# A change to a kernel

A Trainium2 kernel in raw Bass. Each change is traced through the code before it is run; then its result is given, and at the end why.

## The inputs

From the reference program:

~~~python
kernel_name = 'mk_adaln_ffn_d1_seqx_r4_045ed9'
_drawn_inputs = setup_inputs
def setup_inputs(seed: int=0):
    np.random.seed(seed)
    _w = jnp.asarray
    def _rec_inputs():
        import jax
        import jax.numpy as jnp
        _rk = jax.random.key(seed)
        x = -1.394e-06 + 0.9999 * jax.random.normal(jax.random.fold_in(_rk, 1), (64, 64, 512), jnp.float32)
        _lenS = 64 - jax.random.randint(jax.random.fold_in(_rk, 7), (64,), 0, max(1, 64 // 4) + 1, jnp.int32)
        _lenS2 = 64 - jax.random.randint(jax.random.fold_in(_rk, 8), (64,), 0, max(1, 64 // 4) + 1, jnp.int32)
        cond_2048 = -0.00499425 + 1.0058 * jax.random.normal(jax.random.fold_in(_rk, 11), (64, 512), jnp.float32)
        return (x, cond_2048)
    x, cond_2048 = _rec_inputs()
    def _L0_cond_setup():
        import jax, jax.numpy as jnp
        import numpy as np
        B, T, D = (16, 128, 512)
        key = jax.random.key(seed)
        k0, k1, k2, k3 = jax.random.split(key, 4)
        scale = 1.0 / np.sqrt(D)
        return {'initial_state': jax.random.normal(k0, (B, D), jnp.float32), 'inputs': jax.random.normal(k1, (B, T, D), jnp.float32), 'W_ih': jax.random.normal(k2, (D, 3 * D), jnp.float32) * scale, 'W_hh': jax.random.normal(k3, (D, 3 * D), jnp.float32) * scale, 'b_ih': jnp.zeros((3 * D,), jnp.float32), 'b_hh': jnp.zeros((3 * D,), jnp.float32)}
    _L0_cond_all = _L0_cond_setup()
    _L0_cond_in = {k: v for k, v in _L0_cond_all.items() if k in ('W_ih', 'W_hh', 'b_ih', 'b_hh')}
    del _L0_cond_all
    def _L0_ffn_setup():
        import jax, jax.numpy as jnp
        import numpy as np
        EPS = 1e-07
        def per_token_quant_int8(x, eps=EPS):
            absmax = jnp.max(jnp.abs(x), axis=-1, keepdims=True)
            scale = jnp.maximum(absmax, eps) / 127.0
            q = jnp.clip(jnp.round(x / scale), -128, 127).astype(jnp.int8)
            return (q, scale)
        key = jax.random.key(seed)
        k1, k2, k3, k4 = jax.random.split(key, 4)
        B, S, IN, OUT = (4, 1024, 512, 512)
        x = jax.random.normal(k1, (B, S, IN), dtype=jnp.float32)
        weight = jax.random.randint(k2, (OUT, IN), -127, 128, dtype=jnp.int32).astype(jnp.int8)
        w_scale = jax.random.uniform(k3, (OUT, 1), dtype=jnp.float32) * 0.01 + 0.0001
        bias = jax.random.normal(k4, (OUT,), dtype=jnp.float32)
        return {'x': x, 'weight': weight, 'w_scale': w_scale, 'bias': bias}
    _L0_ffn_all = _L0_ffn_setup()
    _L0_ffn_in = {k: v for k, v in _L0_ffn_all.items() if k in ('weight', 'w_scale', 'bias')}
    del _L0_ffn_all
    return {'x': x, 'cond_2048': cond_2048, 'L0_cond_W_ih': _L0_cond_in['W_ih'], 'L0_cond_W_hh': _L0_cond_in['W_hh'], 'L0_cond_b_ih': _L0_cond_in['b_ih'], 'L0_cond_b_hh': _L0_cond_in['b_hh'], 'L0_ffn_weight': _L0_ffn_in['weight'], 'L0_ffn_w_scale': _L0_ffn_in['w_scale'], 'L0_ffn_bias': _L0_ffn_in['bias']}
def setup_inputs(seed=0):
    import zlib
    import numpy as np
    out = dict(_drawn_inputs(seed))
    spreads = {'L0_cond_b_ih': (0.0, 0.1), 'L0_cond_b_hh': (0.0, 0.1)}
    factors = {}
    for name, (base, spread) in spreads.items():
        noise = np.random.default_rng([zlib.crc32(name.encode()), seed]).standard_normal(out[name].shape)
        drawn = base * np.exp(spread * noise) if base else spread * noise
        out[name] = jnp.asarray(drawn.astype(out[name].dtype))
    for name, factor in factors.items():
        out[name] = (out[name] * factor).astype(out[name].dtype)
    return out
~~~

## The kernel

This version passes the check below. Parts that the changes do not touch are left out, as marked.

~~~python
from contextlib import ExitStack
import concourse.bass as bass
from concourse import mybir
def gru_int8_kernel(nc, x_cols, x, cond, W_ih, W_hh, b_ih, b_hh, weight_t, w_scale, ffn_bias, out):
    F32, F32R = mybir.dt.float32, mybir.dt.float32r
    BF16, F16 = mybir.dt.bfloat16, mybir.dt.float16
    I8, I32 = mybir.dt.int8, mybir.dt.int32
    ALU, ACT = mybir.AluOpType, mybir.ActivationFunctionType
    AXIS_X = mybir.AxisListType.X
    B, T, D = x.shape
    P = 128
    K = D // P
    HALF = D // 2
    G = 3 * D
    RZ = 2 * HALF
# ... lines 16 to 24 stand in the diff
    MAGIC = 1.5 * 2.0 ** 23
    ctx = ExitStack()
    with ctx:
        def sb(name, shape, dt=F32):
            return ctx.enter_context(nc.sbuf_tensor(name, shape, dt))
# ... lines 30 to 34 left out
        wih = sb("wih", [P, K, G])
# ... lines 36 to 39 left out
        bias_rzn = sb("bias_rzn", [P, 3 * HALF])
        bias_hh = sb("bias_hh", [P, 3 * HALF])
# ... lines 42 to 47 left out
        t_hi = sb("t_hi", [P, 4, 2, RZ], F32R)
        s_hi = sb("s_hi", [P, 4, 2, P], F32R)
        t_lo = sb("t_lo", [P, 4, 2, RZ], F32R)
        s_lo = sb("s_lo", [P, 4, 2, P], F32R)
        b11, b12 = wih[:, 0:2, 0:RZ], wih[:, 0:2, RZ:N0]
        b21, b22 = wih[:, 2:4, 0:RZ], wih[:, 2:4, RZ:N0]
        T1, T2, T3, T4 = range(4)
        t_raw = [b11, b22, wih[:, 0:2, N0:], b21]
        S1, S2, S3, S4 = range(4)
# ... lines 57 to 63 stand in the diff
        tail_y = wih[:, 1, 0:RZ].rearrange("p (i c) -> p i c", i=2)
        tail_rounded = wih[:, 2, 0:RZ].rearrange("p (i c) -> p i c", i=2)
        tail_clipped, tail_acc = wih[:, 3, 0:HALF], wih[:, 3, HALF:RZ]
        tail_scaled, wscale_half = wih[:, 0, N0:N0 + HALF], wih[:, 0, N0 + HALF:]
        fbias_half = wih[:, 1, N0:N0 + HALF]
        x_raw = sb("x_raw", [P, 2, K, P])
# ... lines 70 to 74 left out
        rz = sb("rz", [P, RZ])
# ... lines 76 to 96 left out
        ps_gi = [bank("ps_gi_rz0"), bank("ps_gi_rz1"), bank("ps_gi_n")]
# ... lines 98 to 107 left out
        biases_loaded, h0_loaded = sem("biases_loaded"), sem("h0_loaded")
# ... lines 109 to 112 left out
        biases_ready, ffn_w_ready = sem("biases_ready"), sem("ffn_w_ready")
        wih_hi_ready, wih_lo_ready = sem("wih_hi_ready"), sem("wih_lo_ready")
        x_loaded = [sem("x_loaded0"), sem("x_loaded1")]
        x0_loaded = [sem("x0_loaded0"), sem("x0_loaded1")]
        x0_hi_ready = sem("x0_hi_ready")
        x_hi_ready, x_lo_ready = sem("x_hi_ready"), sem("x_lo_ready")
# ... lines 119 to 142 left out
        t_ready, t_hi_ready, t_lo_ready = sem("t_ready"), sem("t_hi_ready"), sem("t_lo_ready")
        s_ready, s_hi_ready, s_lo_ready = sem("s_ready"), sem("s_hi_ready"), sem("s_lo_ready")
# ... lines 145 to 148 left out
        n1_done, n2_done = sem("n1_done"), sem("n2_done")
        p1_sum_ready = sem("p1_sum_ready")
        u2_ready, u2_step_ready = sem("u2_ready"), sem("u2_step_ready")
        u3_ready, v_ready = sem("u3_ready"), sem("v_ready")
        c11_taken, c12_taken, c21_taken, c22_taken = sem("c11_taken"), sem("c12_taken"), sem("c21_taken"), sem("c22_taken")
        n1_taken, n2_taken = sem("n1_taken"), sem("n2_taken")
        x_tok_loaded = [sem("x_tok_loaded0"), sem("x_tok_loaded1")]
        y_stored = [sem("y_stored0"), sem("y_stored1")]
        def wait(eng, semaphore, count):
            if not (isinstance(count, int) and count <= 0):
                eng.wait_ge(semaphore, count)
        LAST = PAIRS - 1
        WARM = 7
        def is_step(t, which):
# ... lines 163 to 171 stand in the diff
            return not isinstance(p, int) or 0 <= p < PAIRS
        def steps(eng, body):
            for trip in range(FILL):
                body(trip)
            with eng.Fori(FILL, TRIPS - 2) as trip:
                body(trip)
            for trip in range(TRIPS - 2, TRIPS):
# ... lines 179 to 181 left out
        def finish_y(eng, p, s):
            if is_pair(p):
# ... lines 184 to 187 left out
                eng.tensor_tensor(ffn16[:], acc_scaled[:], fbias_row[:], ALU.add).then_inc(ffn16_ready, 1)
# ... lines 189 to 191 left out
                eng.tensor_tensor(y_tok[:, s], x_tok[:, s], ffn16[:], ALU.add).then_inc(y_ready, 1)
        block = ctx.enter_context(nc.Block())
        @block.sync
        def _(sp):
            def load_x(p, s):
                if is_pair(p):
                    if isinstance(p, int) and p == 2:
                        sp.wait_ge(x0_lo_ready, 2)
                    else:
                        wait(sp, x_hi_ready, p - 2)
                        wait(sp, x_lo_ready, p - 2)
                    sp.dma_start(x_raw[:, s].rearrange("p k n -> p (k n)"),
                                 x_cols[bass.ds(p, 1)].rearrange("a p m -> (a p) m")
                                 ).then_inc(x_loaded[s], 16)
            def load_x_tok(p, s):
                if is_pair(p):
                    wait(sp, y_ready, p - 1)
# ... lines 209 to 211 left out
            def store_y(p, s):
                if is_pair(p):
                    sp.wait_ge(y_ready, p + 1)
# ... lines 215 to 221 left out
            for piece in range(3 * K):
                k, cols = piece // 3, slice((piece % 3) * RZ, (piece % 3 + 1) * RZ)
                sp.dma_start(wih[:, k, cols], W_ih[k * P:(k + 1) * P, cols]).then_inc(wih_loaded[piece], 16)
# ... lines 225 to 228 left out
            sp.wait_ge(wih_loaded[4], 16)
            for half in range(2):
                sp.dma_start(h[half * B:(half + 1) * B, 0], cond[:, half * HALF:(half + 1) * HALF]
                             ).then_inc(h0_loaded, 16)
            for vec, tile in ((b_ih, bias_rzn), (b_hh, bias_hh)):
                gates = vec.rearrange("(a g h c) -> h a g c", a=1, g=3, h=2)
                for half in range(2):
                    sp.dma_start(tile[half * B:(half + 1) * B].rearrange("p (g c) -> p g c", g=3),
                                 gates[half].broadcast_to([B, 3, HALF])).then_inc(biases_loaded, 16)
            for j in range(2):
                for k in (j, 2 + j):
                    sp.dma_start(whh[:, k, 0:N0], W_hh[k * P:(k + 1) * P, 0:N0]).then_inc(whh_rz_loaded[k], 16)
            for j in range(2):
# ... lines 242 to 254 stand in the diff
                        for half in range(2):
# ... lines 256 to 262 stand in the diff
                                     ).then_inc(halves_loaded, 16)
                        sp.dma_start(fbias_half[rows], ffn_bias[cols].rearrange("(a n) -> a n", a=1
                                                                                ).broadcast_to([B, HALF])
                                     ).then_inc(halves_loaded, 16)
                        for i in range(2):
                            sp.dma_start(tail_x[rows, i], x_steps[T - 2 + i, :, cols]).then_inc(tail_x_loaded, 16)
                if is_wino(trip):
                    load_x_tok(2 * trip - 1, 1)
                    load_x(2 * trip + 4, 0)
                    load_x(2 * trip + 5, 1)
                    store_y(2 * trip - 2, 0)
                    load_x_tok(2 * trip, 0)
                    store_y(2 * trip - 1, 1)
# ... lines 276 to 287 stand in the diff
                sp.wait_ge(semaphore, 1)
                for half in ((0, 1) if i == 0 else (0,)):
                    sp.dma_start(out_steps[T - 2 + i, :, half * HALF:(half + 1) * HALF], tail_y[HEADS[half], i]
                                 ).then_inc(tail_stored, 16)
            sp.wait_ge(last_y_ready, 1)
            sp.dma_start(out_steps[T - 4], y_tok[0:B, 0]).then_inc(tail_stored, 16)
            sp.wait_ge(y_stored[0], 32 * (PAIRS // 2 - 1))
            sp.wait_ge(y_stored[1], 32 * (PAIRS // 2 - 1))
            sp.wait_ge(tail_stored, 16 * 6)
        @block.gpsimd
        def _(pool):
# ... lines 299 to 301 left out
                               pattern=[[-1, P]], channel_multiplier=1).then_inc(ident_ready, 1)
            def split_x_lo(p, s):
                if is_pair(p):
# ... lines 305 to 327 stand in the diff
                wait(pool, p3_done, nth)
                a11, a12, a21, a22 = x_raw[:, 0, 0:2], x_raw[:, 0, 2:4], x_raw[:, 1, 0:2], x_raw[:, 1, 2:4]
                pool.tensor_tensor(s_raw[S3], a11, a21, ALU.subtract).then_inc(s_ready, 1)
                pool.tensor_tensor(s_raw[S1], a21, a22, ALU.add).then_inc(s_ready, 1)
                pool.wait_ge(s_ready, 4 * nth + 2)
                pool.tensor_tensor(s_raw[S2], s_raw[S1], a11, ALU.subtract).then_inc(s_ready, 1)
                pool.wait_ge(s_ready, 4 * nth + 3)
                pool.tensor_tensor(s_raw[S4], a12, s_raw[S2], ALU.subtract).then_inc(s_ready, 1)
            def split_s_lo(i, count):
# ... lines 337 to 362 stand in the diff
                    pool.wait_ge(rz_ready, t + 1)
                    pool.tensor_tensor(zh[:], rz[:, HALF:RZ], h[:, s % 2], ALU.mult).then_inc(zh_ready, 1)
                    pool.tensor_scalar(omz[:], rz[:, HALF:RZ], -1.0, 1.0, ALU.mult, ALU.add
                                       ).then_inc(omz_ready, 1)
                    if is_wino(trip):
                        wino_work(trip, s)
# ... lines 369 to 399 stand in the diff
            pool.wait_ge(tail_acc_ready, 1)
            pool.tensor_tensor(tail_scaled[:], tail_acc[:], wscale_half[:], ALU.mult).then_inc(tail_scaled_ready, 1)
            pool.wait_ge(tail_scaled_ready, 1)
            pool.tensor_tensor(tail_ffn16[:, 0], tail_scaled[:], fbias_half[:], ALU.add).then_inc(tail0_ffn16_ready, 1)
            pool.wait_ge(tail0_ffn16_ready, 1)
            pool.tensor_tensor(tail_y[:, 0], tail_x[:, 0], tail_ffn16[:, 0], ALU.add).then_inc(tail0_y_ready, 1)
# ... lines 406 to 408 left out
            pool.tensor_tensor(y_tok[:, 0], x_tok[:, 0], ffn16[:], ALU.add).then_inc(last_y_ready, 1)
        @block.scalar
        def _(act):
            def split_x_hi(p, s, nth=0):
                if is_pair(p):
                    if isinstance(p, int) and p <= PLAIN:
                        wait(act, gi_done[2], p - 1)
                    elif s == 0:
                        act.wait_ge(n1_done, (p - PLAIN) // 2 if isinstance(p, int) else nth)
                    else:
                        act.wait_ge(n2_done, nth + 1)
                    act.wait_ge(x_loaded[s], 8 * (p - s) + 16 * s)
                    act.activation(x_hi[:, s], x_raw[:, s], ACT.Copy).then_inc(x_hi_ready, 1)
            def copy_qT(i, bank_):
                act.wait_ge(tail_qT_done, i + 1)
                act.activation(tail_qT[:, i].rearrange("p j n -> p (j n)"), bank_[:, 0:HALF], ACT.Copy, bias=-MAGIC
                               ).then_inc(tail_qT_ready, 1)
            def copy_hT(t_next, slot):
                act.wait_ge(hT_done, t_next + 1)
                act.activation(hT[:, slot].rearrange("p k b -> p (k b)"), ps_hT[:, 0:2 * P], ACT.Copy
                               ).then_inc(hT_ready, 1)
            for piece in range(3 * K):
                k, cols = piece // 3, slice((piece % 3) * RZ, (piece % 3 + 1) * RZ)
                if piece in (0, 2):
                    part = slice(piece, piece + 2)
                    act.wait_ge(x0_loaded[piece // 2], 16)
                    act.activation(x_hi[:, 0, part], x_raw[:, 0, part], ACT.Copy).then_inc(x0_hi_ready, 1)
                act.wait_ge(wih_loaded[piece], 16)
# ... lines 437 to 457 stand in the diff
                    act.wait_ge(n_pre_ready, t + 1)
                    act.activation(gate, gate, ACT.Tanh).then_inc(n_ready, 1)
                    if s % 2 == 0 and is_pair(pair - 1):
                        if isinstance(trip, int) and pair == 1:
                            act.wait_ge(ones_ready, 1)
                        act.wait_ge(inv_ready, pair)
                        wait(act, inv_cols_done, pair - 1)
                        act.activation(inv_wide[:], ones[:], ACT.Copy, scale=inv[:]).then_inc(inv_wide_ready, 1)
                    if is_step(t, T - 1):
                        act.wait_ge(tail_ffn_done, 1)
                        act.activation(tail_acc[:], ps_gi[2][:, 0:HALF], ACT.Copy, scale=tail_scale[:, 0]
                                       ).then_inc(tail_acc_ready, 1)
                        act.wait_ge(tail_x_loaded, 64)
                        act.activation(ps_gi_d[:, HALF:], tail_x[:, 1], ACT.Copy).then_inc(tail_x1_ready, 1)
                        copy_qT(1, ps_hT)
                        act.wait_ge(tail1_y_ready, 1)
                        act.dma_start(out_steps[T - 1, :, HALF:], tail_y[HEADS[1], 1]).then_inc(tail_stored, 16)
                        act.wait_ge(last_y_ready, 1)
                        act.dma_start(out_steps[T - 3], y_tok[B:P, 0]).then_inc(tail_stored, 16)
                        continue
# ... lines 478 to 490 stand in the diff
            dve.memset(warm[:], 1.0).then_inc(warm_ready, 1)
            dve.memset(ones[:], 1.0).then_inc(ones_ready, 1)
            for piece in range(3 * K):
                k, cols = piece // 3, slice((piece % 3) * RZ, (piece % 3 + 1) * RZ)
                if piece in (0, 2):
                    part = slice(piece, piece + 2)
                    dve.wait_ge(x0_hi_ready, piece // 2 + 1)
                    dve.tensor_tensor(x_lo[:, 0, part], x_raw[:, 0, part], x_hi[:, 0, part].bitcast(F32), ALU.subtract
                                      ).then_inc(x0_lo_ready, 1)
                dve.wait_ge(wih_hi_ready, piece + 1)
                dve.tensor_tensor(wih_lo[:, k, cols], wih[:, k, cols], wih_hi[:, k, cols].bitcast(F32), ALU.subtract
                                  ).then_inc(wih_lo_ready, 1)
            dve.wait_ge(biases_ready, 1)
# ... lines 504 to 515 left out
            def take_n(bank_, ps, done, count, taken):
                dve.wait_ge(done, count)
                for t2 in range(2):
                    for half in range(2):
                        rows = slice(half * B, (half + 1) * B)
                        last = dve.tensor_tensor(gi[rows, ps, t2, RZ:], bank_[t2 * B:(t2 + 1) * B, half * HALF:(half + 1) * HALF],
                                                 bias_rzn[rows, RZ:], ALU.add)
                last.then_inc(taken, 1)
# ... lines 524 to 526 left out
            def take_c11(nth):
                dve.wait_ge(p2_done, nth + 1)
                for t2 in range(2):
                    last = take_rz(ps_gi[0], p1_sum, 0, 0, t2)
                last.then_inc(c11_taken, 1)
            def take_c12(nth):
                dve.wait_ge(p3_done, nth + 1)
                dve.wait_ge(v_ready, nth + 1)
                for t2 in range(2):
                    last = take_rz(ps_gi[1], v, 1, 0, t2)
                last.then_inc(c12_taken, 1)
            def take_c21(nth):
                dve.wait_ge(p4_done, nth + 1)
                dve.wait_ge(u3_ready, nth + 1)
                for t2 in range(2):
                    last = take_rz(ps_gi[0], u3, 0, 1, t2)
                last.then_inc(c21_taken, 1)
            def take_c22(nth):
                dve.wait_ge(v_ready, nth + 1)
                for t2 in range(2):
                    last = take_rz(ps_gi_d, v, 1, 1, t2)
                last.then_inc(c22_taken, 1)
            def take_p1(nth):
                dve.wait_ge(p1_done, nth + 1)
                dve.wait_ge(tok_biases_ready, 1)
                dve.tensor_tensor(p1_sum, ps_gi[0][:], bias_first, ALU.add).then_inc(p1_sum_ready, 1)
            def make_u2(nth):
                dve.wait_ge(p6_done, nth + 1)
                dve.wait_ge(p1_sum_ready, nth + 1)
                dve.tensor_tensor(u2, ps_gi[1][:], p1_sum, ALU.add).then_inc(u2_ready, 1)
            def make_u3(nth):
                dve.wait_ge(p7_done, nth + 1)
                dve.wait_ge(u2_step_ready, nth + 1)
                dve.tensor_tensor(u3, ps_gi_d[:], u2, ALU.add).then_inc(u3_ready, 1)
            def make_v(nth):
# ... lines 562 to 592 stand in the diff
                    own, other = slice(t2 * B, (t2 + 1) * B), slice((1 - t2) * B, (2 - t2) * B)
                    dve.wait_ge(h_ready, u + 1)
# ... lines 595 to 600 left out
                    dve.tensor_scalar(scale[own, ps], absmax[own], absmax_other[own], 1.0 / QMAX, ALU.max, ALU.mult
                                      ).then_inc(scale_ready, 1)
            def invert(p, ps, rows, u, nth):
                if is_pair(p):
                    dve.wait_ge(scale_ready, u + 1)
                    wait(dve, inv_wide_ready, nth)
                    dve.reciprocal(inv[rows], scale[rows, ps]).then_inc(inv_ready, 1)
            def tail_step(i):
                buf = (T - 1 + i) % 2
                dve.wait_ge(h_ready, T - 1 + i)
# ... lines 611 to 623 left out
                if i == 1:
                    dve.wait_ge(rz_ready, T)
# ... lines 626 to 659 left out
            def body(trip):
                for s in range(BODY):
                    t = BODY * trip + s
                    pair, ps, t2 = 2 * trip + s // 2, s // 2, s % 2
# ... lines 664 to 678 left out
                    elif is_step(t, T - 1):
# ... lines 680 to 682 left out
                    elif t2 == 0:
                        take_gi(pair + 1, 1 - ps, 0)
                        quantize(pair - 2, ps, t)
                    else:
                        take_gi(pair + 1, 1 - ps, 1)
                        take_gi(pair + 1, 1 - ps, 2)
                        scale_acc(pair - 2, ps)
                    dve.wait_ge(rz_done, t + 1)
                    if not after_wino(trip):
# ... lines 692 to 702 stand in the diff
                        row_max(t - 1, s % 2, 1 - t2, 1 - ps if t2 == 0 else ps)
                    dve.wait_ge(n_done, t + 1)
                    dve.tensor_tensor(gate, ps_n[:, 0:HALF], bias_hn[:], ALU.add
                                      ).then_inc(hn_b_ready, 1)
                    dve.wait_ge(hn_b_ready, t + 1)
                    dve.wait_ge(rz_ready, t + 1)
# ... lines 709 to 715 stand in the diff
                        dve.wait_ge(gi_used[2], gi_count(pair, 2))
                    dve.tensor_tensor(gate, gate, gi[:, ps, t2, RZ:], ALU.add
                                      ).then_inc(n_pre_ready, 1)
                    if t2 == 0:
                        invert(pair - 1, 1 - ps, slice(0, P), t - 1, pair - 1)
# ... lines 721 to 725 left out
                    dve.tensor_tensor(h[:, (s + 1) % 2], gate, zh[:], ALU.add).then_inc(h_ready, 1)
                    if isinstance(t, int) and t == 1:
# ... lines 728 to 737 left out
            dve.tensor_tensor(ffn16[:], ps_ffn[:], fbias_row[:], ALU.add).then_inc(last_ffn16_ready, 1)
# ... lines 739 to 743 left out
            dve.tensor_tensor(tail_ffn16[:, 1], ps_rz[:, 0:HALF], fbias_half[:], ALU.add).then_inc(tail1_ffn16_ready, 1)
            dve.wait_ge(tail1_ffn16_ready, 1)
            dve.wait_ge(tail_x1_ready, 1)
            dve.tensor_tensor(tail_y[:, 1], ps_gi_d[:, HALF:], tail_ffn16[:, 1], ALU.add).then_inc(tail1_y_ready, 1)
        @block.tensor
        def _(pe):
            PARTS = ((x_hi, wih_hi), (x_lo, wih_hi), (x_hi, wih_lo))
            def gi_matmuls(p, ps, i, k_range):
                if not is_pair(p):
# ... lines 753 to 759 stand in the diff
                cols = slice(i * RZ, (i + 1) * RZ)
                for k in k_range:
                    for part, (xs, ws) in enumerate(PARTS):
                        last = pe.matmul(gi_bank(p, i)[:], xs[:, ps, k], ws[:, k, cols],
                                         start=(k == 0 and part == 0), stop=(k == K - 1 and part == 2))
                if k_range[-1] == K - 1:
                    last.then_inc(gi_done[i], 1)
# ... lines 767 to 787 left out
            def transpose_inv(p):
                if is_pair(p):
                    pe.wait_ge(inv_wide_ready, p + 1)
                    pe.transpose(inv_cols, inv_wide[:], ident[:]).then_inc(inv_cols_done, 1)
            def ffn_products(p):
                if is_pair(p):
                    pe.wait_ge(q_ready, p + 1)
                    wait(pe, acc_scaled_ready, p)
                    for i, (j, kh, k) in enumerate(chunks):
                        last = pe.matmul(ps_ffn[:], q[:, 2 * j + kh], ffn_w[:, k], start=(i == 0), stop=(i == K - 1))
                    last.then_inc(ffn_done, 1)
# ... lines 799 to 813 left out
            def late_fill(t):
# ... lines 815 to 834 left out
                elif t == T - 2:
                    ffn_products(LAST - 2)
                    pe.wait_ge(gi_used[0], PLAIN + 2)
# ... lines 838 to 840 left out
                else:
                    pe.wait_ge(gi_used[1], PLAIN + 2)
                    transpose_tail_q(0, ps_gi[1])
                    ffn_products(LAST - 1)
                    pe.wait_ge(gi_used[2], PLAIN + 1)
                    tail_products(0, ps_gi[2])
                    keep_clock(4)
            def later_fill(t):
# ... lines 849 to 856 left out
                elif t == T - 3:
                    gi_matmuls(LAST, 1, 2, range(K - 1, K))
# ... lines 859 to 864 left out
            def by_w(bank_, a, c, k, col, first, final):
                cols = slice(col * RZ, (col + 1) * RZ)
                return product(bank_, x_hi[:, a, c], x_lo[:, a, c], wih_hi[:, k, cols], wih_lo[:, k, cols], first, final)
            def by_t(bank_, a_hi, a_lo, i, c, first, final):
                return product(bank_, a_hi, a_lo, t_hi[:, i, c], t_lo[:, i, c], first, final)
# ... lines 870 to 876 stand in the diff
                last = by_w(ps_gi[0], 0, c, c, 0, c == 0, c == 1)
                if c == 1:
# ... lines 879 to 936 stand in the diff
                for c in range(K):
                    last = by_w(ps_gi[2], 1, c, c, 2, c == 0, c == K - 1)
                last.then_inc(n2_done, 1)
            def wino_fill(trip, s):
                if s == 0:
                    ffn_products(2 * trip - 2)
# ... lines 943 to 980 left out
            for piece in range(3 * K):
# ... lines 982 to 986 left out
                if piece > 0:
                    pe.wait_ge(wih_lo_ready, piece)
                    first_gi(piece - 1, 2)
            pe.wait_ge(wih_lo_ready, 3 * K)
            first_gi(3 * K - 1, 2)
            pe.wait_ge(ident_ready, 1)
            pe.wait_ge(h0_loaded, 32)
# ... lines 994 to 1000 stand in the diff
                    pair, ps, t2 = 2 * trip + s // 2, s // 2, s % 2
                    pe.wait_ge(hT_ready, t + 1)
                    h_products(s, isinstance(t, int) and t == 0)
                    if is_wino(trip):
                        wino_fill(trip, s)
# ... lines 1006 to 1027 stand in the diff
                    transpose_h(t + 1, (s + 1) % 2)
                    if is_wino(trip):
# ... lines 1030 to 1043 stand in the diff
            transpose_tail_q(1, ps_hT)
            keep_clock(3)
            pe.wait_ge(tail_rounded_ready, 2)
            tail_products(1, ps_rz)
def kernel(x, cond_2048, L0_cond_W_ih, L0_cond_W_hh, L0_cond_b_ih, L0_cond_b_hh,
# ... lines 1049 to 1055 left out
    weight_t = np.ascontiguousarray(np.asarray(L0_ffn_weight).T).view(np.int32)
# ... lines 1057 to 1073 left out
~~~

## The check

Each version is built for the chip and then run in the instruction-level simulator with its race detector on. The run must end, and the outputs must be finite and agree with the reference within bounds. A version can fail by a data race, a semaphore race, a deadlock, NaN or inf, wrong values, a read of memory that it has not written, or a refusal by the build. The simulator fills memory that was never written with NaN and refuses most reads of bytes that still belong to an earlier tile.

## Change 1, to the kernel above

~~~diff
--- before.py
+++ after.py
@@ -16,9 +16,9 @@
     PAIRS = T // 2
     BODY = 4
     TRIPS = T // BODY
-    FILL = 3
-    W_FIRST, W_LAST = 2, TRIPS - 3
-    PLAIN = 2 * W_FIRST + 2
+    FILL = 2
+    W_LAST = TRIPS - 3
+    PLAIN = 2
     RING = BODY
     N0 = 2 * RZ
     EPS, QMAX = 1e-7, 127.0
@@ -57,7 +57,7 @@
         s_raw = [wih[:, i // 2, RZ + (i % 2) * HALF:RZ + (i % 2 + 1) * HALF].rearrange("p (c n) -> p c n", c=2)
                  for i in range(4)]
         bias_first, bias_step = wih[:, 0, N0:], wih[:, 1, N0:]
-        p1_sum = wih[:, 2, RZ:N0]
+        p1_sum = sb("p1_sum", [P, RZ])[:]
         u2, u2_step = wih[:, 2, N0:], wih[:, 3, N0:]
         u3, v = u2, u2_step
         tail_x = wih[:, 0, 0:RZ].rearrange("p (i c) -> p i c", i=2)
@@ -163,9 +163,9 @@
             return isinstance(t, int) and t == which
         HEADS = [slice(0, B), slice(B, P)]
         def is_wino(trip):
-            return not isinstance(trip, int) or W_FIRST <= trip <= W_LAST
+            return not isinstance(trip, int) or trip <= W_LAST
         def after_wino(trip):
-            return not isinstance(trip, int) or W_FIRST < trip <= W_LAST + 1
+            return not isinstance(trip, int) or 0 < trip <= W_LAST + 1
         def gi_count(p, i):
             return p + 1 if p < PLAIN else p - (LAST - 1) + PLAIN + (1 if i < 2 else 0)
         def is_pair(p):
@@ -242,13 +242,14 @@
                 for k in (j, 2 + j):
                     sp.dma_start(whh[:, k, N0:], W_hh[k * P:(k + 1) * P, N0:]).then_inc(whh_n_loaded[k], 16)
             load_x(2, 0)
+            load_x(3, 1)
             sp.dma_start(ffn_w8[:], weight_t.rearrange("(k p) n -> p k n", p=P)).then_inc(w8_loaded, 16)
             sp.dma_start(wscale_row[:], w_scale.rearrange("n a -> a n").broadcast_to([P, D])
                          ).then_inc(ffn_consts_loaded, 16)
             sp.dma_start(fbias_row[:], ffn_bias.rearrange("(a n) -> a n", a=1).broadcast_to([P, D])
                          ).then_inc(ffn_consts_loaded, 16)
             def body(trip):
-                if isinstance(trip, int) and trip == 1:
+                if isinstance(trip, int) and trip == 0:
                     sp.wait_ge(t_lo_ready, 1)
                     for vec, tiles in ((b_ih, (bias_first, bias_step)), (b_hh, (u2, u2_step))):
                         gates = vec.rearrange("(a g h c) -> h a g c", a=1, g=3, h=2)
@@ -256,7 +257,7 @@
                             sp.dma_start(tiles[half].rearrange("p (g c) -> p g c", g=2),
                                          gates[half][:, 0:2].broadcast_to([P, 2, HALF])).then_inc(tok_biases_loaded, 16)
                 if isinstance(trip, int) and trip == W_LAST + 1:
-                    sp.wait_ge(n1_done, W_LAST - W_FIRST + 1)
+                    sp.wait_ge(n1_done, W_LAST + 1)
                     for half, rows in enumerate(HEADS):
                         cols = slice(half * HALF, (half + 1) * HALF)
                         sp.dma_start(wscale_half[rows], w_scale[cols].rearrange("n a -> a n").broadcast_to([B, HALF])
@@ -276,12 +277,7 @@
                     return
                 for s in range(2):
                     pair = 2 * trip + s
-                    if trip < W_FIRST and pair > 0:
-                        load_x(pair + 2, s)
                     load_x_tok(pair - 1, 1 - s)
-                    if pair == 2 * W_FIRST - 1:
-                        load_x(PLAIN, 0)
-                        load_x(PLAIN + 1, 1)
                     store_y(pair - 2, s)
             steps(sp, body)
             for i, semaphore in enumerate((tail0_y_ready, tail1_y_ready)):
@@ -305,23 +301,25 @@
                     pool.wait_ge(x_hi_ready, p)
                     pool.tensor_tensor(x_lo[:, s], x_raw[:, s], x_hi[:, s].bitcast(F32), ALU.subtract
                                        ).then_inc(x_lo_ready, 1)
-            split_x_lo(1, 1)
-            pool.wait_ge(biases_loaded, 64)
-            pool.tensor_tensor(bias_rzn[:, 0:RZ], bias_rzn[:, 0:RZ], bias_hh[:, 0:RZ], ALU.add
-                               ).then_inc(biases_ready, 1)
-            pool.wait_ge(h0_loaded, 32)
             def make_t(i):
                 a, b = ((b12, b11), (b22, b11), (b22, b12), (b21, b22))[i]
                 pool.tensor_tensor(t_raw[i], a, b, ALU.subtract).then_inc(t_ready, 1)
-            def split_t_lo(i, nth):
-                pool.wait_ge(t_hi_ready, nth + 1)
-                pool.tensor_tensor(t_lo[:, i], t_raw[i], t_hi[:, i].bitcast(F32), ALU.subtract).then_inc(t_lo_ready, 1)
             def add_tok_biases():
                 pool.wait_ge(tok_biases_loaded, 64)
                 pool.tensor_tensor(bias_first, bias_first, u2, ALU.add).then_inc(tok_bias_sums, 1)
                 pool.tensor_tensor(bias_step, bias_step, u2_step, ALU.add).then_inc(tok_bias_sums, 1)
                 pool.wait_ge(tok_bias_sums, 2)
                 pool.tensor_tensor(bias_step, bias_step, bias_first, ALU.subtract).then_inc(tok_biases_ready, 1)
+            split_x_lo(1, 1)
+            pool.wait_ge(wih_lo_ready, 3 * K)
+            make_t(T3)
+            pool.wait_ge(biases_loaded, 64)
+            pool.tensor_tensor(bias_rzn[:, 0:RZ], bias_rzn[:, 0:RZ], bias_hh[:, 0:RZ], ALU.add
+                               ).then_inc(biases_ready, 1)
+            make_t(T1)
+            pool.wait_ge(t_ready, 2)
+            make_t(T2)
+            pool.wait_ge(h0_loaded, 32)
             def make_s(p, nth):
                 pool.wait_ge(x_loaded[0], 8 * p)
                 pool.wait_ge(x_loaded[1], 8 * p + 16)
@@ -337,26 +335,32 @@
                 pool.wait_ge(s_hi_ready, count)
                 pool.tensor_tensor(s_lo[:, i], s_raw[i], s_hi[:, i].bitcast(F32), ALU.subtract).then_inc(s_lo_ready, 1)
             def wino_work(trip, s):
-                nth = trip - W_FIRST
                 if s == 0:
                     split_x_lo(2 * trip + 2, 0)
-                    split_s_lo(S3, 4 * nth + 4)
-                    split_s_lo(S2, 4 * nth + 4)
+                    if isinstance(trip, int) and trip == 0:
+                        make_s(PLAIN, 0)
+                    split_s_lo(S3, 4 * trip + 4)
+                    split_s_lo(S2, 4 * trip + 4)
                 elif s == 1:
+                    if isinstance(trip, int) and trip == 0:
+                        add_tok_biases()
                     split_x_lo(2 * trip + 3, 1)
-                    split_s_lo(S1, 4 * nth + 4)
+                    split_s_lo(S1, 4 * trip + 4)
                 elif s == 2:
-                    split_s_lo(S4, 4 * nth + 4)
+                    split_s_lo(S4, 4 * trip + 4)
+                    if isinstance(trip, int) and trip == 0:
+                        pool.wait_ge(t_ready, 3)
+                        make_t(T4)
                     finish_y(pool, 2 * trip - 2, 0)
                 else:
                     finish_y(pool, 2 * trip - 1, 1)
-                    make_s(2 * trip + 4, nth + 1)
+                    make_s(2 * trip + 4, trip + 1)
             def body(trip):
                 for s in range(BODY):
                     t = BODY * trip + s
                     pair, ps = 2 * trip + s // 2, s // 2
                     if is_wino(trip) and s == 2:
-                        pool.wait_ge(u2_ready, trip - W_FIRST + 1)
+                        pool.wait_ge(u2_ready, trip + 1)
                         pool.wait_ge(tok_biases_ready, 1)
                         pool.tensor_tensor(u2_step, u2, bias_step, ALU.add).then_inc(u2_step_ready, 1)
                     wait(pool, h_ready, t)
@@ -369,31 +373,8 @@
                         continue
                     if trip == W_LAST + 1 and s < 2:
                         split_x_lo(2 * trip + 2 + s, s)
-                    if trip < W_FIRST and s % 2 == 0:
-                        split_x_lo(pair + 2, ps)
                     if s % 2 == 1:
                         finish_y(pool, pair - 2, ps)
-                    if t == 0:
-                        make_t(T3)
-                    elif t == 1:
-                        make_t(T1)
-                    elif t == 2:
-                        pool.wait_ge(t_ready, 2)
-                        make_t(T2)
-                    elif t == 3:
-                        pool.wait_ge(t_ready, 3)
-                        make_t(T4)
-                        split_t_lo(T3, 0)
-                    elif t == 4:
-                        split_t_lo(T1, 1)
-                    elif t == 5:
-                        split_t_lo(T2, 2)
-                    elif t == 6:
-                        split_t_lo(T4, 3)
-                        add_tok_biases()
-                    elif t == 7:
-                        pool.wait_ge(t_lo_ready, 4)
-                        make_s(PLAIN, 0)
             steps(pool, body)
             pool.wait_ge(halves_loaded, 64)
             pool.wait_ge(tail_x_loaded, 64)
@@ -437,21 +418,28 @@
                 act.activation(wih_hi[:, k, cols], wih[:, k, cols], ACT.Copy).then_inc(wih_hi_ready, 1)
                 if piece == 8:
                     split_x_hi(1, 1)
+            def split_t_hi(i, count):
+                act.wait_ge(t_ready, count)
+                act.activation(t_hi[:, i], t_raw[i], ACT.Copy).then_inc(t_hi_ready, 1)
+            def split_s_hi(nth):
+                for i, count in ((S3, 1), (S1, 2), (S2, 3), (S4, 4)):
+                    act.wait_ge(s_ready, 4 * nth + count)
+                    act.activation(s_hi[:, i], s_raw[i], ACT.Copy).then_inc(s_hi_ready, 1)
             copy_hT(0, 0)
+            split_t_hi(T3, 1)
+            split_t_hi(T1, 2)
+            split_t_hi(T2, 3)
             def body(trip):
                 for s in range(BODY):
                     t = BODY * trip + s
                     pair = 2 * trip + s // 2
-                    if is_wino(trip) or trip == W_LAST + 1:
-                        if s < 2:
-                            split_x_hi(2 * trip + 2 + s, s, trip - W_FIRST)
-                        if s == 0 and is_wino(trip):
-                            for i, count in ((S3, 1), (S1, 2), (S2, 3), (S4, 4)):
-                                act.wait_ge(s_ready, 4 * (trip - W_FIRST) + count)
-                                act.activation(s_hi[:, i], s_raw[i], ACT.Copy).then_inc(s_hi_ready, 1)
+                    if s < 2 and not is_step(t, 0) and (is_wino(trip) or trip == W_LAST + 1):
+                        split_x_hi(2 * trip + 2 + s, s, trip)
+                    if s == 0 and not is_step(t, 0) and is_wino(trip):
+                        split_s_hi(trip)
                     act.wait_ge(rz_pre_ready, t + 1)
                     act.activation(rz[:], ps_rz[:], ACT.Sigmoid).then_inc(rz_ready, 1)
-                    if isinstance(t, int) and t == 0:
+                    if is_step(t, 0):
                         split_x_hi(2, 0)
                     if is_step(t, T - 1):
                         copy_qT(0, ps_gi[1])
@@ -478,13 +466,10 @@
                     if s % 2 == 0:
                         wait(act, scaled_ready, pair - 1)
                     copy_hT(t + 1, (s + 1) % RING)
-                    if isinstance(trip, int) and trip < W_FIRST:
-                        if s % 2 == 0 and t > 0:
-                            split_x_hi(pair + 2, s // 2)
-                        if 1 <= t <= 4:
-                            act.wait_ge(t_ready, t)
-                            act.activation(t_hi[:, (T3, T1, T2, T4)[t - 1]], t_raw[(T3, T1, T2, T4)[t - 1]], ACT.Copy
-                                           ).then_inc(t_hi_ready, 1)
+                    if is_step(t, 0):
+                        split_s_hi(0)
+                    elif is_step(t, 2):
+                        split_t_hi(T4, 4)
             steps(act, body)
         @block.vector
         def _(dve):
@@ -562,31 +547,40 @@
                 dve.wait_ge(p5_done, nth + 1)
                 dve.wait_ge(u2_step_ready, nth + 1)
                 dve.tensor_tensor(v, ps_gi[2][:], u2_step, ALU.add).then_inc(v_ready, 1)
+            def split_t_lo(i, count):
+                dve.wait_ge(t_hi_ready, count)
+                dve.tensor_tensor(t_lo[:, i], t_raw[i], t_hi[:, i].bitcast(F32), ALU.subtract).then_inc(t_lo_ready, 1)
             def wino_begin(trip, s):
-                nth = trip - W_FIRST
                 if s == 0:
                     if after_wino(trip):
-                        make_v(nth - 1)
-                        take_c12(nth - 1)
-                        take_c21(nth - 1)
+                        make_v(trip - 1)
+                        take_c12(trip - 1)
+                        take_c21(trip - 1)
                     else:
                         take_gi(PLAIN - 1, 1, 0)
+                        split_t_lo(T3, 1)
                     quantize(2 * trip - 2, 0, BODY * trip)
                 elif s == 1:
                     if not after_wino(trip):
                         take_gi(PLAIN - 1, 1, 1)
-                    take_n(ps_gi[2], 1, n2_done, nth + 1, n2_taken)
+                    take_n(ps_gi[2], 1, n2_done, trip + 1, n2_taken)
                     if after_wino(trip):
-                        take_c22(nth - 1)
+                        take_c22(trip - 1)
+                    else:
+                        split_t_lo(T2, 3)
                     scale_acc(2 * trip - 2, 0)
                 elif s == 2:
-                    take_p1(nth)
-                    make_u2(nth)
+                    take_p1(trip)
+                    make_u2(trip)
                     quantize(2 * trip - 1, 1, BODY * trip + 2)
-                    make_u3(nth)
+                    make_u3(trip)
+                    if isinstance(trip, int) and trip == 0:
+                        split_t_lo(T1, 2)
                 else:
-                    take_n(ps_gi[1], 0, n1_done, nth + 1, n1_taken)
-                    take_c11(nth)
+                    take_n(ps_gi[1], 0, n1_done, trip + 1, n1_taken)
+                    take_c11(trip)
+                    if isinstance(trip, int) and trip == 0:
+                        split_t_lo(T4, 4)
                     scale_acc(2 * trip - 1, 1)
             def row_max(u, buf, t2, ps):
                 if not isinstance(u, int) or u >= 0:
@@ -692,11 +686,11 @@
                         dve.wait_ge(gi_used[0], gi_count(pair, 0))
                         dve.wait_ge(gi_used[1], gi_count(pair, 1))
                     elif ps == 0:
-                        dve.wait_ge(c11_taken, trip - W_FIRST)
-                        dve.wait_ge(c12_taken, trip - W_FIRST)
+                        dve.wait_ge(c11_taken, trip)
+                        dve.wait_ge(c12_taken, trip)
                     else:
-                        dve.wait_ge(c21_taken, trip - W_FIRST)
-                        dve.wait_ge(c22_taken, trip - W_FIRST)
+                        dve.wait_ge(c21_taken, trip)
+                        dve.wait_ge(c22_taken, trip)
                     dve.tensor_tensor(ps_rz[:], ps_rz[:], gi[:, ps, t2, 0:RZ], ALU.add
                                       ).then_inc(rz_pre_ready, 1)
                     if not is_step(t, T - 1):
@@ -709,7 +703,7 @@
                     dve.tensor_tensor(gate, gate, rz[:, 0:HALF], ALU.mult).then_inc(r_hn_ready, 1)
                     dve.wait_ge(r_hn_ready, t + 1)
                     if after_wino(trip):
-                        dve.wait_ge(n1_taken if ps == 0 else n2_taken, trip - W_FIRST + ps)
+                        dve.wait_ge(n1_taken if ps == 0 else n2_taken, trip + ps)
                     elif isinstance(trip, int) and pair == PLAIN - 1:
                         dve.wait_ge(n2_taken, 1)
                     else:
@@ -753,7 +747,7 @@
                     return
                 if k_range[0] == 0:
                     if p == LAST - 1:
-                        pe.wait_ge((c21_taken, c12_taken, n2_taken)[i], W_LAST - W_FIRST + 1 + (i == 2))
+                        pe.wait_ge((c21_taken, c12_taken, n2_taken)[i], W_LAST + 1 + (i == 2))
                     elif gi_bank(p, i) is ps_gi[i]:
                         wait(pe, gi_used[i], gi_count(p, i) - 1)
                     pe.wait_ge(x_lo_ready, p)
@@ -870,7 +864,7 @@
             def p1(trip, c):
                 if c == 0:
                     if after_wino(trip):
-                        pe.wait_ge(c21_taken, trip - W_FIRST)
+                        pe.wait_ge(c21_taken, trip)
                     else:
                         pe.wait_ge(gi_used[0], PLAIN)
                     pe.wait_ge(x_lo_ready, 2 * trip + 2)
@@ -879,58 +873,62 @@
                     last.then_inc(p1_done, 1)
             def p2(trip, c):
                 if c == 0:
-                    pe.wait_ge(p1_sum_ready, trip - W_FIRST + 1)
+                    pe.wait_ge(p1_sum_ready, trip + 1)
                 last = by_w(ps_gi[0], 0, 2 + c, 2 + c, 0, c == 0, c == 1)
                 if c == 1:
                     last.then_inc(p2_done, 1)
             def p6(trip, c):
                 if c == 0:
                     if after_wino(trip):
-                        pe.wait_ge(c12_taken, trip - W_FIRST)
+                        pe.wait_ge(c12_taken, trip)
                     else:
                         pe.wait_ge(gi_used[1], PLAIN)
-                        pe.wait_ge(t_lo_ready, 4)
-                    pe.wait_ge(s_lo_ready, 4 * (trip - W_FIRST) + 2)
+                        pe.wait_ge(t_lo_ready, 2)
+                    pe.wait_ge(s_lo_ready, 4 * trip + 2)
                 last = by_t(ps_gi[1], s_hi[:, S2, c], s_lo[:, S2, c], T2, c, c == 0, c == 1)
                 if c == 1:
                     last.then_inc(p6_done, 1)
             def p7(trip, c):
                 if c == 0 and after_wino(trip):
-                    pe.wait_ge(c22_taken, trip - W_FIRST)
+                    pe.wait_ge(c22_taken, trip)
                 last = by_t(ps_gi_d, s_hi[:, S3, c], s_lo[:, S3, c], T3, c, c == 0, c == 1)
                 if c == 1:
                     last.then_inc(p7_done, 1)
             def p4(trip, c):
                 if c == 0:
-                    pe.wait_ge(c11_taken, trip - W_FIRST + 1)
+                    pe.wait_ge(c11_taken, trip + 1)
                     pe.wait_ge(x_lo_ready, 2 * trip + 3)
+                    if not after_wino(trip):
+                        pe.wait_ge(t_lo_ready, 4)
                 last = by_t(ps_gi[0], x_hi[:, 1, 2 + c], x_lo[:, 1, 2 + c], T4, c, c == 0, c == 1)
                 if c == 1:
                     last.then_inc(p4_done, 1)
             def p5(trip, c):
                 if c == 0:
-                    pe.wait_ge(n2_taken, trip - W_FIRST + 1)
-                    pe.wait_ge(s_lo_ready, 4 * (trip - W_FIRST) + 3)
+                    pe.wait_ge(n2_taken, trip + 1)
+                    pe.wait_ge(s_lo_ready, 4 * trip + 3)
+                    if not after_wino(trip):
+                        pe.wait_ge(t_lo_ready, 3)
                 last = by_t(ps_gi[2], s_hi[:, S1, c], s_lo[:, S1, c], T1, c, c == 0, c == 1)
                 if c == 1:
                     last.then_inc(p5_done, 1)
             def p3(trip, c):
                 if c == 0:
-                    pe.wait_ge(n1_taken, trip - W_FIRST + 1)
-                    pe.wait_ge(s_lo_ready, 4 * (trip - W_FIRST) + 4)
+                    pe.wait_ge(n1_taken, trip + 1)
+                    pe.wait_ge(s_lo_ready, 4 * trip + 4)
                 last = product(ps_gi[1], s_hi[:, S4, c], s_lo[:, S4, c], wih_hi[:, 2 + c, RZ:N0], wih_lo[:, 2 + c, RZ:N0],
                                c == 0, c == 1)
                 if c == 1:
                     last.then_inc(p3_done, 1)
             def n1(trip, c):
                 if c == 0:
-                    pe.wait_ge(u2_ready, trip - W_FIRST + 1)
+                    pe.wait_ge(u2_ready, trip + 1)
                 last = by_w(ps_gi[1], 0, c, c, 2, c == 0, c == K - 1)
                 if c == K - 1:
                     last.then_inc(n1_done, 1)
             def n2(trip):
                 if after_wino(trip):
-                    pe.wait_ge(v_ready, trip - W_FIRST)
+                    pe.wait_ge(v_ready, trip)
                 else:
                     pe.wait_ge(gi_used[2], PLAIN - 1)
                     pe.wait_ge(x_lo_ready, PLAIN - 1)
@@ -994,7 +992,6 @@
             transpose_h(0, 0)
             gi_matmuls(1, 1, 0, range(K))
             gi_matmuls(1, 1, 1, range(K))
-            gi_matmuls(1, 1, 2, range(1))
             def body(trip):
                 for s in range(BODY):
                     t = BODY * trip + s
@@ -1006,22 +1003,8 @@
                     elif is_step(t, T - 8):
                         ffn_products(pair - 2)
                         n2(trip)
-                    elif isinstance(t, int) and t == 0:
-                        gi_matmuls(1, 1, 2, range(1, K))
-                        gi_matmuls(2, 0, 0, range(1))
-                    elif isinstance(t, int) and t == 1:
-                        gi_matmuls(2, 0, 0, range(2, K))
-                        gi_matmuls(2, 0, 1, range(K - 2))
-                    elif isinstance(t, int) and t > T - 8:
+                    else:
                         late_fill(t)
-                    elif t2 == 0:
-                        ffn_products(pair - 2)
-                        gi_matmuls(pair + 1, 1 - ps, 1, range(K - 1, K))
-                        gi_matmuls(pair + 1, 1 - ps, 2, range(K - 1))
-                    else:
-                        transpose_inv(pair - 1)
-                        gi_matmuls(pair + 2, ps, 0, range(K))
-                        gi_matmuls(pair + 2, ps, 1, range(K - 2))
                     if is_step(t, T - 1):
                         continue
                     pe.wait_ge(h_ready, t + 1)
@@ -1030,14 +1013,8 @@
                         wino_rest(trip, s)
                     elif is_step(t, T - 8):
                         gi_matmuls(LAST - 1, 0, 0, range(1))
-                    elif isinstance(t, int) and t == 0:
-                        gi_matmuls(2, 0, 0, range(1, 2))
-                    elif isinstance(t, int) and t > T - 8:
+                    else:
                         later_fill(t)
-                    elif t2 == 0:
-                        gi_matmuls(pair + 1, 1 - ps, 2, range(K - 1, K))
-                    else:
-                        gi_matmuls(pair + 2, ps, 1, range(K - 2, K if t == BODY * W_FIRST - 1 else K - 1))
             steps(pe, body)
             keep_clock(12)
             pe.wait_ge(hT_ready, T)
~~~

### Trace

1. Hunks in order.
- Constants: FILL 3→2, W_FIRST removed (effectively 0), PLAIN 6→2. Here T=64, TRIPS=16, W_LAST=13, HALF=256, RZ=512.
- `p1_sum` leaves `wih[:, 2, RZ:N0]` for its own [128, 512] fp32 tile.
- `is_wino` and `after_wino` are rebased to trip 0.
- sync: `load_x(3, 1)` joins the prologue, the token biases load in trip 0, and the plain `load_x` calls go.
- gpsimd: `make_t(T3)`, T1 and T2 run in the prologue. `make_s(PLAIN, 0)`, `add_tok_biases` and `make_t(T4)` go into trip 0's `wino_work`. `split_t_lo` leaves this engine.
- scalar: `split_t_hi` and `split_s_hi` are new, with trip 0 special cases.
- vector: `split_t_lo` arrives in `wino_begin`, and the counts are rebased.
- tensor: waits are rebased, `t_lo_ready` is split into 2, 3 and 4, and the plain fills are removed.

2. The T chain. T3 = b22−b12 goes to `wih[:, 0:2, N0:]`, T1 = b12−b11 to b11, T2 = b22−T1 to b22, T4 = b21−T2 to b21. gpsimd first does `pool.wait_ge(wih_lo_ready, 3 * K)`, so the hi and lo splits have read all of `wih`. T2 waits for `t_ready` 2, so T3 has read the old b22 and T1 is complete. T4 waits for `t_ready` 3. The hi order is T3, T1, T2, T4, with `t_hi_ready` counts 1 to 4. The lo order on vector is T3 (1), T2 (3), T1 (2), T4 (4). The tensor waits match: T3 and T2 are ready at 2 (p6, p7), T1 at 3 (p5), T4 at 4 (p4).

3. Does anything overwrite a raw T too early? `bias_first` and `bias_step` lie on raw T3. sync waits `t_lo_ready, 1`, whose first increment is T3's lo split, and that waited for T3's hi. This is safe. `s_raw` lies on b12, last read by T3 and T1; gpsimd waited for `t_ready` 2 before `make_s`. This is safe. The old `p1_sum` lay on raw T2, which `make_t(T4)` and the lo split still need in trip 0; the new tile avoids that.

4. Does trip 0 start without a cycle? scalar needs `t_ready` 3 before its body, and gpsimd gets there with `wih_lo_ready` and `biases_loaded`, both supplied by prologues. Vector at s=0 needs `gi_done` for pair 1 bank 0 (issued by tensor before its body) and `t_hi_ready` 1. After sigmoid 0, scalar does `split_x_hi(2, 0)`, waiting `gi_done[2]` at 1 and `x_loaded[0]` at 8*2 = 16. gpsimd's `split_x_lo(2, 0)` waits `x_hi_ready` 2. `make_s(2, 0)` waits `x_loaded[0]` 16 and `x_loaded[1]` 32 (pairs 1 and 3), both loaded in the prologue. scalar's `split_s_hi(0)` then gets `s_ready` 1 to 4, and gpsimd's `split_s_lo(S3, 4)` gets `s_hi_ready` 4. No cycle appears in the printed lines; part of `wino_fill` and `wino_rest` is left out, so the tensor order there is not judged.

5. Token biases: sync trip 0 waits `t_lo_ready` 1, raised by vector at s=0. gpsimd waits `tok_biases_loaded` 64 at s=1, and vector's `take_p1` at s=2 waits `tok_biases_ready`. This closes.

6. Who protects `x_raw` from the next load? `make_s` reads `a11, a12` from `x_raw[:, 0]` and `a21, a22` from `x_raw[:, 1]`. But for p = 2, `load_x(p, s)` waits only `x_hi_ready, p - 2` and `x_lo_ready, p - 2`. No wait on `s_ready` stands there, so the guard is sound only if `make_s` comes before the counted `split_x_lo` on gpsimd.
Before: `make_s(PLAIN, 0)` ran at t=7, and `split_x_lo(6, 0)` and `(7, 1)` in trip 2, after it.
Steady trips after the change: `make_s(2 * trip + 4, trip + 1)` at s=3 of trip 0 is `make_s(4, 1)`; `split_x_lo(4, 0)` is at s=0 of trip 1, later on the same queue. `load_x(6, 0)` waits `x_lo_ready` 4, hence after `make_s(4, 1)`. This closes.

7. The same question for trip 0. `wino_work(0, 0)` now reads:
`split_x_lo(2 * trip + 2, 0)`
`if isinstance(trip, int) and trip == 0:` `make_s(PLAIN, 0)`.
The order is reversed: pair 2's lo split comes first, `make_s(2, 0)` second. `x_lo_ready` counts 1 from `split_x_lo(1, 1)` and 2 from `split_x_lo(2, 0)`. `x_hi_ready` counts 1 from `split_x_hi(1, 1)` and 2 from `split_x_hi(2, 0)`.
sync trip 0, being `is_wino(0)`, does `load_x_tok(-1, 1)` (no pair, skipped) and then `load_x(2 * trip + 4, 0)` = `load_x(4, 0)`. p=4 takes the else branch: both waits are for 2. Both are met when `split_x_lo(2, 0)` completes, before any instruction of `make_s(2, 0)` need have run. The DMA then writes all of `x_raw[:, 0]` with pair 4.

8. Does another wait on sync order it? Ahead of that load in trip 0 stand only `t_lo_ready` 1 and the four token bias DMAs, which sync issues without waiting for them. `t_lo_ready` 1 depends on raw T3, its hi copy and pair 1's projections, not on `s_ready`. Prologue waits concern weights and pairs 2 and 3. Nothing orders `load_x(4, 0)` after `make_s`.

9. What still reads `x_raw[:, 0]` then? S3 reads a11 and a21, S2 reads a11 after `s_ready` 2, S4 reads a12 after `s_ready` 3. That is a chain of four dependent gpsimd operations. The Trainium skill (DMA page) puts HWDGE's first byte near 0.6 µs, so S4's read of a12 may well overlap the write or follow it; in any case no semaphore joins the two. S2 or S4 could mix pair 4 with pair 2, but the unordered pair of accesses exists on any schedule.

10. Slot 1: `load_x(5, 1)` waits `x_lo_ready` 3, from `split_x_lo(3, 1)` at s=1, after `make_s(2, 0)`'s reads of a21 and a22 on the same queue. S3 and S1, the only readers of slot 1, were waited on through `s_ready` 2 inside `make_s`. This closes, so only slot 0 is exposed.

11. Remaining places. `n2(0)` waits `gi_used[2]` 1 and `x_lo_ready` 1. `split_x_hi(3, 1)` at trip 0 waits `n2_done` 1 before overwriting slot 1. `split_x_hi(4, 0, 1)` waits `n1_done` (4−2)//2 = 1. In trip 2, the first loop trip, nth=2 gives `n1_done` 2. sync at W_LAST+1 waits `n1_done` 14, one per trip 0 to 13. `gi_matmuls(62, ...)` waits c21 and c12 at 14 and n2 at 15, consistent. The new tile costs 2 KiB per partition; the total cannot be formed from the printed lines.

12. Weighing: counts, T order and bias overlay hold. The fault is the load of pair 4 into `x_raw[:, 0]`, released by `x_lo_ready` 2 while `make_s(2, 0)`, queued after that increment, still reads the tile. It is met in trip 0 on every schedule as an unordered read and write. Wrong values would be its consequence, but a race detector should report first. The forecast is a data race.

Verdict before the run: it fails with a data race (chance of passing: 5 in 100).

### Result

The version failed with a data race.

~~~text
RaceCondition: Single-core race (core 0)
WRITE(x_raw) without proper synchronization with prior op READ(x_raw) which is Pool instruction #16, but this WRITE is only synchronized with Pool instructions through #15. The current op is SDMA packets on HWDGE queue of SP (qSPDynamicHW) engines 0,1,2,3,4,5,6,7,8,9,10,11,12,13,14,15 (#38 on engine 0).
Prior Instruction I-270 :  PL TensorTensor wait:S[x_loaded1]>=32 out=[dt.float32@wih_set+2048:[[6144, 128], [1, 256]]] in=[dt.float32@x_raw_set:[[1024, 128], [1, 256]], dt.float32@x_raw_set+512:[[1024, 128], [1, 256]]] op=AluOpType.subtract  update:S[s_ready]++1
Current Instruction I-97 :  SP DMACopy wait:S[x_lo_ready]>=2 out=[dt.float32@x_raw_set:[[1024, 128], [1, 512]]] in=[dt.float32@x_cols_set+262144:[[512, 128], [1, 512]]] queue=qSPDynamicHW mode=Copy oob_is_err=True cce_op=AluOpType.bypass single_packet=False ant_dge_precooked=True  update:S[x_loaded0]+=16
~~~

## Trying a fix

Step 7 found this. I-270, Pool #16, is `make_s(PLAIN, 0)`'s S3 subtract, reading `x_raw`; I-97 is `load_x(4, 0)`, whose `x_lo_ready` 2 reaches only Pool #15, `split_x_lo(2, 0)`. That increment must follow every `make_s` read, as in later trips.

~~~diff
--- before.py
+++ after.py
@@ -337,7 +337,7 @@
             def wino_work(trip, s):
                 if s == 0:
-                    split_x_lo(2 * trip + 2, 0)
                     if isinstance(trip, int) and trip == 0:
                         make_s(PLAIN, 0)
+                    split_x_lo(2 * trip + 2, 0)
                     split_s_lo(S3, 4 * trip + 4)
                     split_s_lo(S2, 4 * trip + 4)
~~~

`x_lo_ready` 2 now follows all four sums of `make_s(2, 0)` on the Pool queue, so `load_x(4, 0)` is ordered after every read of slot 0. No count or space changes. `make_s` needs only the prologue's loads 16 and 32, so the swap adds no cycle. The main risk is a second fault hidden by this one, likely in the left-out order of `wino_fill` and `wino_rest` against the split `t_lo_ready` waits. A pass is the likelier end. Chance of passing: 77 in 100.

The patched version passed the check.

The run confirms that putting `make_s(PLAIN, 0)` first cures the race in the simulator; it was not run on a chip. The guess about left-out tensor order met no deadlock. "That increment must follow every `make_s` read" is too strong: a sync wait on `s_ready` 4 before `load_x(4, 0)` would also order it. The patch makes `split_x_lo(2, 0)`, and `p1` in trip 0 behind it, wait for `make_s`; slot 1 needs no mending.

## Why change 1 failed

The rule, from the code and the message: a load may overwrite a buffer only when a wait or an explicit drain orders it after every compute instruction's read of the old contents. In the first kernel `make_s(PLAIN, 0)` ran at `t == 7`, ahead of `split_x_lo(6, 0)` in trip 2, so the counted split followed it on Pool.

On a chip. The Trainium skill says engines synchronize only through semaphores, so a chip could get mixed pairs (not run).

The trace in hindsight. Step 7 decided it: "The order is reversed", with `load_x(4, 0)` released at count 2; step 8 showed that no other sync wait covers the read. The result bears out both.

Two side statements are false. Step 9's "a chain of four dependent gpsimd operations" overstates it: S3 and S1 have no wait between them, and the data chain is S1, S2, S4, although S2's wait covers S3 too. Step 11's "`gi_matmuls(62, ...)`" should be pair 30, as PAIRS = 32, LAST = 31 and LAST − 1 = 30; its counts 14 and 15 stand.

Step 4 rests partly on left-out lines for the tensor order. The pass of the patched version settles its deadlock doubt for the simulator.

To carry over. When a change adds a reader of a reused tile or moves a reader against the operation whose count releases the reload, check that the reload's waits, taken together, cover that reader too, not merely another one. The count may come from the reader itself or from an operation ordered after it.
